# A change to a kernel

A Trainium2 kernel in raw Bass. Each change is traced through the code before it is run; then its result is given, and at the end why.

## The inputs

The reference program's inputs, by name, type and shape:

~~~text
L0_attn_x: float32 [4, 1024, 128]
L0_attn_norm_w: float32 [128]
L0_attn_norm_b: float32 [128]
L0_attn_W_in: float32 [256, 128]
L0_attn_b_in: float32 [256]
L0_attn_A: float32 [256, 16]
L0_attn_B_ssm: float32 [256, 16]
L0_attn_C_ssm: float32 [256, 16]
L0_attn_W_out: float32 [128, 256]
L0_attn_b_out: float32 [128]
L0_ffn_in_proj_w: float32 [384, 128]
L0_ffn_in_proj_b: float32 [384]
L0_ffn_out_proj_w: float32 [128, 128]
L0_ffn_out_proj_b: float32 [128]
L0_ffn_ln1_g: float32 [128]
L0_ffn_ln1_b: float32 [128]
L0_ffn_ln2_g: float32 [128]
L0_ffn_ln2_b: float32 [128]
L0_ffn_w_group: float32 [128, 4]
L0_ffn_b_group: float32 [4]
L0_ffn_w_expert: float32 [4, 128, 2]
L0_ffn_b_expert: float32 [4, 2]
L0_ffn_w1: float32 [8, 128, 256]
L0_ffn_b1: float32 [8, 256]
L0_ffn_w2: float32 [8, 256, 128]
L0_ffn_b2: float32 [8, 128]
L1_attn_W_kv_down: float32 [128, 128]
L1_attn_W_k_up: float32 [128, 128]
L1_attn_W_v_up: float32 [128, 128]
L1_attn_W_q: float32 [128, 128]
L1_attn_W_q_rope: float32 [128, 32]
L1_attn_W_k_rope: float32 [128, 32]
L1_attn_W_o: float32 [128, 128]
L1_ffn_ln1_w: float32 [128]
L1_ffn_ln1_b: float32 [128]
L1_ffn_w_qkv: float32 [128, 384]
L1_ffn_w_proj: float32 [128, 128]
L1_ffn_ln2_w: float32 [128]
L1_ffn_ln2_b: float32 [128]
L1_ffn_gate_w: float32 [128, 8]
L1_ffn_gate_b: float32 [8]
L1_ffn_w1: float32 [8, 128, 512]
L1_ffn_w2: float32 [8, 512, 128]
~~~

## The kernel

This version passes the check below. Parts that the changes do not touch are left out, as marked.

~~~python
from contextlib import ExitStack
import numpy as np
import concourse.bass as bass
from concourse import mybir
F32 = mybir.dt.float32
BF16 = mybir.dt.bfloat16
ACT = mybir.ActivationFunctionType
ALU = mybir.AluOpType
AX = mybir.AxisListType
B, S, D = 4, 1024, 128
NT = 32
TB = 8
H, HD = 16, 8
UNITS = B * H
EPS = 1e-5
NEG = -1.0e30
class Tok:
    def __init__(self, eng):
        self.eng, self.need, self.sem, self.val = eng, False, None, 0
class Queues:
    ENG = ("tensor", "scalar", "vector", "gpsimd", "sync")
    def __init__(self, nc, ctx):
        self.nc, self.ctx = nc, ctx
        self.q = {e: [] for e in self.ENG}
        self.last = {e: None for e in self.ENG}
        self.dma_n = {}
        self.dma_sems = {}
        self.dma_open = []
    def op(self, eng, fn, *waits):
        t = Tok(eng)
        self.q[eng].append((self.flat(waits), fn, t))
        self.last[eng] = t
        return t
    def pe(self, fn, *w):
        return self.op("tensor", fn, *w)
    def act(self, fn, *w):
        return self.op("scalar", fn, *w)
    def dve(self, fn, *w):
        return self.op("vector", fn, *w)
    def pool(self, fn, *w):
        return self.op("gpsimd", fn, *w)
    def flat(self, waits):
# ... lines 43 to 50 left out
    def dma(self, stream, dst, src, *waits, eng="sync"):
        n = self.dma_n.get(stream, 0)
        self.dma_n[stream] = n + 1
        if stream not in self.dma_sems:
            self.dma_sems[stream] = self.ctx.enter_context(self.nc.semaphore("d_" + stream))
        t = Tok("dma")
        t.need, t.sem, t.val = True, self.dma_sems[stream], 16 * (n + 1)
        self.q[eng].append((self.flat(waits), lambda e: e.dma_start(dst, src), t))
        self.dma_open.append(t)
        return t
    def barrier(self, *extra):
        ends = [self.last[e] for e in ("tensor", "scalar", "vector", "gpsimd") if self.last[e] is not None]
        for e in self.ENG:
            self.q[e].append((self.flat([ends, extra]), None, None))
        return ends
    def finish(self, toks):
        self.q["sync"].append((self.flat([toks]), None, None))
    def emit(self, block):
        for e in ("tensor", "scalar", "vector", "gpsimd"):
            sem = self.ctx.enter_context(self.nc.semaphore("s_" + e))
# ... lines 71 to 75 left out
        def program(name):
            def run(eng):
                seen = {}
                for waits, fn, t in self.q[name]:
                    best = {}
                    for w in waits:
                        if w.val > best.get(id(w.sem), (None, 0))[1]:
                            best[id(w.sem)] = (w.sem, w.val)
                    for k, (s, v) in best.items():
                        if seen.get(k, 0) < v:
                            eng.wait_ge(s, v)
                            seen[k] = v
                    if fn is None:
                        continue
                    ins = fn(eng)
                    if t.eng == "dma":
                        ins.then_inc(t.sem, 16)
                    elif t.need:
                        ins.then_inc(t.sem, 1)
            return run
        block.tensor(program("tensor"))
# ... lines 97 to 100 left out
class Bank:
    def __init__(self, t):
        self.t, self.free = t, None
def build(nc, ins, out):
    with ExitStack() as ctx:
        q = Queues(nc, ctx)
        def sb(name, shape, dt=F32):
            return ctx.enter_context(nc.sbuf_tensor(name, shape, dt))
        X = sb("X", [128, NT, 128])
        Z = sb("Z", [128, NT, 128])
        W = sb("W", [128, NT, 128])
        ZT = sb("ZT", [128, NT * 128])
        VP = sb("VP", [128, NT, 168])
        PB = sb("PB", [128, 12, 512])
        NB = 4
        RK = sb("RK", [128, NB, 4, 1024], BF16)
        W1 = sb("W1", [128, 8 * 512])
        W2 = sb("W2", [128, 8 * 4 * 128])
        OS = sb("OS", [128, 2, 512])
        WT = sb("WT", [128, 1920])
# ... lines 121 to 123 left out
        bc = sb("bc", [128, 6, 128])
        cols = sb("cols", [128, 40])
        st = sb("st", [128, NT, 6])
        mv = sb("mv", [128, NT, 2])
        rs = sb("rs", [128, 4, NT])
        small = sb("small", [128, 4, 64])
        halves = sb("halves", [128, 8])
        nms = sb("nms", [24, 4, 128], BF16)
        gs = sb("gs", [128, 14, NT * 8])
        ctt = W2[0:8, 2048:3072].rearrange("p (a b) -> p a b", a=2)
        b2s = sb("b2s", [8, 128])
        bank = [Bank(ctx.enter_context(nc.psum_tensor(f"bank{i}", [128, 512], F32))) for i in range(8)]
        QD = nc.dram_tensor("q_parts", (B, 5, 128, 1024), BF16, kind="Internal").ap()
        KD = nc.dram_tensor("k_parts", (B, 5, 128, 1024), BF16, kind="Internal").ap()
        RQD = nc.dram_tensor("rq_parts", (B, 5, 32, 1024), BF16, kind="Internal").ap()
        RKD = nc.dram_tensor("rk_parts", (B, 5, 32, 1024), BF16, kind="Internal").ap()
        def load(stream, dst, src, *w, eng="sync"):
            return q.dma(stream, dst, src, *w, eng=eng)
        xin = ins["x"].rearrange("(t p) d -> p t d", p=128)
        tx = [q.dma("x%d" % b, X[:, 8 * b:8 * b + 8, :], xin[:, 8 * b:8 * b + 8, :]) for b in range(B)]
        t_cols = load("c_cols", cols[:, :], ins["cols"], eng="scalar")
        t_idf = load("c_idf", identf[:, :], ins["identf"], eng="scalar")
        t_idb = load("c_idb", identb[:, :], ins["identb"], eng="scalar")
        t_mask = load("c_mask", maskb[:, :], ins["maskb"], eng="scalar")
        t_bc = load("c_bc", bc[:, :, :], ins["rows"].partition_broadcast(128), eng="scalar")
        wssm = WT[:, 0:1280]
        t_ws = load("c_ws", wssm, ins["w_ssm"], eng="scalar")
        mn = [0]
        def misc():
            mn[0] += 1
            return bank[5 + mn[0] % 3]
        def run(g):
            for _ in g:
                pass
        def merge(first, needed, rate, *others):
            back.extend((g, rate) for g in others)
            n = 0
            for _ in first:
                n += 1
                if needed is not None and n % rate[0] == 0:
                    next(needed, None)
                for g, r in list(back):
                    if n % r[1] == 0 and next(g, back) is back:
                        back.remove((g, r))
            if needed is not None:
                run(needed)
        back = []
        def ln(src, b, dst, out, *w):
            lo, hi = 8 * b, 8 * b + 8
            k = lnk[0] % 2
            lnk[0] += 1
            a = []
            for t in range(lo, hi):
                a.append(q.dve(lambda e, t=t: e.bn_stats(st[:, t, :], src[:, t, :]), *w))
                if t % 4 == 3:
                    yield
            g = [q.dve(lambda e, t=t: e.bn_aggr(mv[:, t, :], st[:, t, :]), a[t - lo]) for t in range(lo, hi)]
            ve, r = rs[:, 0, lo:hi], rs[:, 2, lo:hi]
            t1 = q.pool(lambda e: e.tensor_scalar(ve, mv[:, lo:hi, 1], EPS, None, ALU.add), g[-1], q.last["gpsimd"])
            t_r = q.pool(lambda e: e.tensor_tensor(r, ve, halves[:, :], ALU.pow), t1, t_hv)
            yield
            for t in range(lo, hi):
                z = q.dve(lambda e, t=t: e.tensor_scalar(dst[:, t, :], src[:, t, :], mv[:, t, 0:1], rs[:, 2, t:t + 1],
                                                         ALU.subtract, ALU.mult), t_r)
            out.append(z)
            yield
        lnk = [0]
        def transposed(src, b, t_src, dst, scale=None, bias=None):
            toks = []
            for c in range(2 * b, 2 * b + 2):
                bk = misc()
                for j in range(4):
                    p = q.pe(lambda e, j=j, c=c, bk=bk: e.transpose(bk.t[:, 128 * j:128 * j + 128], src[:, 4 * c + j, :],
                                                                    identf[:, :]), t_src, bk.free, t_idf)
                o = dst[:, 512 * c:512 * c + 512]
                if scale is None:
                    bk.free = q.act(lambda e, o=o, bk=bk: e.activation(o, bk.t[:, :], ACT.Copy), p)
                else:
                    bk.free = q.act(lambda e, o=o, bk=bk: e.activation(o, bk.t[:, :], ACT.Identity, bias=bias,
                                                                       scale=scale), p, t_cols)
                toks.append(bk.free)
            return toks
        t_hv = q.pool(lambda e: e.memset(halves[:, :], -0.5))
        def chain(gens):
            gens = list(gens)
            live = []
            while gens or live:
                if gens:
                    live.append(gens.pop(0))
                for _ in range(3):
                    for g in list(live):
                        if next(g, live) is live:
                            live.remove(g)
        t_ssm_in = []
        def ssm_in(b):
            z, z2 = [], []
            yield from ln(X, b, Z, z, tx[b])
            yield from ln(Z, b, W, z2, z)
            yield
            t_ssm_in.extend(transposed(W, b, z2, ZT, scale=cols[:, 0:1], bias=cols[:, 1:2]))
        chain(ssm_in(b) for b in range(B))
        w_in = wssm[:, 0:256].rearrange("p (c n) -> p c n", c=2)
        a_rep = wssm[:, 256:512].rearrange("p (c n) -> p c n", c=2)
# ... lines 227 to 270 left out
        t_x = []
# ... lines 272 to 277 left out
        for c in range(8):
# ... lines 279 to 285 left out
            xs = X[:, 4 * c:4 * c + 4, :].rearrange("p a b -> p (a b)")
            bk.free = q.dve(lambda e, xs=xs, bk=bk: e.tensor_tensor(xs, xs, bk.t[:, :], ALU.add), p, t_x[b])
            t_x[b] = bk.free
        q.barrier()
        t_vz = q.pool(lambda e: e.memset(VP[:, :, 144:168], 0.0))
        VH = VP[:, :, 0:144].rearrange("p t (h c) -> p t h c", c=9)
        t_vo = q.pool(lambda e: e.memset(VH[:, :, :, 8:9], 1.0))
        lo3 = OS[:, :, :].rearrange("p a b -> p (a b)").bitcast(BF16)[:, 0:1024].rearrange("p (s n) -> p s n", s=2)
        OS2 = PB[:, 10, :]
        class Prep:
            def __init__(self, layer, wq, wk, wv, qb, kb, vb, wrope, t_w):
                self.causal = layer == 1
                self.wq, self.wk, self.wv, self.qb, self.kb, self.vb, self.wrope, self.t_w = wq, wk, wv, qb, kb, vb, wrope, t_w
                self.wr, self.slot_done, self.n, self.t_v = {}, [None, None], 0, None
                if self.causal:
                    self.q_seq, self.k_seq = ((0, 2), (1, 3), (4,)), ((2, 3), (1, 4), (0,))
                else:
                    self.q_seq, self.k_seq = ((0, 3), (1, 4), (2,)), ((0,), (1,), (2,))
            def parts(self, bkk, p, rows, bias, dst, c, extra=None):
                s = self.n % 2
                self.n += 1
                prev = self.slot_done[s]
                x = PB[0:rows, 4 + 3 * s, :]
                r1 = PB[0:rows, 5 + 3 * s, :]
# ... lines 310 to 328 left out
                self.wr.setdefault(b, []).extend(ds)
            def qkv(self, b, t_zt):
                for c in (2 * b, 2 * b + 1):
                    zc = ZT[:, 512 * c:512 * c + 512]
# ... lines 333 to 363 left out
                    for j in range(4):
                        o = VH[:, 4 * c + j, :, 0:8]
                        if vb is None:
                            bkk.free = q.act(lambda e, o=o, i0=i0, j=j: e.activation(o, i0[:, j], ACT.Copy), p, t_vz, t_vo)
                        else:
                            bkk.free = q.dve(lambda e, o=o, i0=i0, j=j: e.tensor_tensor(
                                o, i0[:, j], vb.rearrange("p (h c) -> p h c", c=8), ALU.add), p, t_bc, t_vz, t_vo)
                    self.t_v = bkk.free
                    yield
        def attention(layer, prep):
            causal = layer == 1
            scale = 1.0 / float(np.sqrt(40.0 if causal else 8.0))
            wr, t_v = prep.wr, prep.t_v
            q.barrier(prep.slot_done)
            for bkk in bank:
                bkk.free = None
            M0 = 96
            E0 = 104
            NS = 6 if causal else 8
            def slot(u, k, r0=0, r1=128):
                s = u % NS
                if not causal:
                    return RK[r0:r1, s // 2, 2 * (s % 2) + k, :]
                if s < 4:
                    return RK[r0:r1, s, k, :]
                return W2[r0:r1, 2048 * (s - 4) + 512 * k:2048 * (s - 4) + 512 * k + 512].bitcast(BF16)
            NK = 4 if causal else 2
            t_fill, ones_t = [], []
            for s in range(NS):
                t_fill.append([q.pool(lambda e, s=s, k=k: e.memset(slot(s, k), 0.0)) for k in range(NK)])
                ones_t.append(q.dma("ld%d" % s, slot(s, 1, M0, M0 + 3), ins["ones"], t_fill[s]))
            loaded = {}
            mained = {}
            maxed = {}
            def fetch(u):
                s, b, h = u % NS, u // H, u % H
                r = slice(8 * h, 8 * h + 8)
                w = [t_fill[s], ones_t[s], wr[b], mained.get(u - NS)]
                L = []
                def cp(k, row, src):
                    L.append(q.dma("ld%d" % s, slot(u, k, row, row + src.shape[0] * src.shape[1]), src, w))
                if causal:
                    cp(0, E0, QD[b, 0:3, r, :])
                    cp(1, E0, KD[b, 2:5, r, :])
                    cp(2, E0, QD[b, 2:5, r, :])
                    cp(3, E0, KD[b, 0:3, r, :])
                    if h < NS:
                        cp(0, 0, RQD[b, 0:3])
                        cp(1, 0, RKD[b, 2:5])
                        cp(2, 0, RQD[b, 2:5])
                        cp(3, 0, RKD[b, 0:3])
                else:
                    for i in range(3):
                        cp(0, 24 * i, QD[b, i:i + 3, r, :])
                        cp(1, 24 * i, KD[b, 0:3, r, :])
                if u >= NS:
                    L.append(q.pool(lambda e: e.memset(slot(u, 0, M0, M0 + 3), 0.0), mained[u - NS],
                                    q.last["gpsimd"]))
                loaded[u] = L
            if causal:
                mains = [(kt, hh, qh, max(0, 128 * kt - 512 * qh)) for kt in range(8) for hh in range(2)
                         for qh in range(kt // 4, 2)]
                maxes = [(qt, kh, min(512, 128 * (qt + 1) - 512 * kh)) for qt in range(8) for kh in range(qt // 4 + 1)]
                t_m2 = q.pool(lambda e: e.memset(small[:, 0:2, 0:16], NEG))
            else:
                mains = [(kt, hh, qh, 0) for kt in range(8) for hh in range(2) for qh in range(2)]
                maxes = [(qt, kh, 512) for qt in range(8) for kh in range(2)]
                t_m2 = None
            n, n2 = len(maxes), len(mains)
            assert n2 == 2 * n
            bmain, bmax, bav, bsel = bank[0:3], bank[3:6], bank[6], bank[7]
            t_nm, sent, t_exp, t_av, t_os = {}, {}, {}, {}, {}
            NPB = 12
            def max_step(u, i):
                qt, kh, wd = maxes[i]
                bkk = bmax[(u * n + i) % 3]
                diag = causal and kh == qt // 4
                w = loaded[u] if i == 0 else None
                p = q.pe(lambda e: e.matmul(bkk.t[:, 0:wd], slot(u, 0)[:, 128 * qt:128 * qt + 128],
                                            slot(u, 1)[:, 512 * kh:512 * kh + wd], start=True, stop=not diag), bkk.free, w)
                if diag:
                    p = q.pe(lambda e: e.matmul(bkk.t[:, wd - 128:wd], identb[:, :], maskb[:, 0:128], start=False,
                                                stop=True), t_idb, t_mask)
                m2 = small[:, u % 2, 0:16]
                bkk.free = q.dve(lambda e: e.tensor_reduce(m2[:, 2 * qt + kh:2 * qt + kh + 1], bkk.t[:, 0:wd], AX.X,
                                                           ALU.max), p, t_m2)
                if i == n - 1:
                    maxed[u] = bkk.free
# ... lines 452 to 469 left out
            def main_step(pr, i):
# ... lines 471 to 480 left out
                if causal:
                    p = q.pe(lambda e: e.matmul(bkk.t[:, c0:512], slot(u, 3)[:, ks], slot(u, 2)[:, qs], start=False,
                                                stop=not diag))
                if diag:
                    p = q.pe(lambda e: e.matmul(bkk.t[:, c0:c0 + 128], identb[:, :], maskb[:, 128:256], start=False,
                                                stop=True))
                mained[u] = p
                o = PB[:, g % NPB, c0:512]
                bkk.free = q.act(lambda e: e.activation(o, bkk.t[:, c0:512], ACT.Exp, scale=scale), p,
                                 t_av.get(g - NPB))
                t_exp[g] = bkk.free
            def av_group(gg):
                for g in range(4 * gg, 4 * gg + 4):
                    pr, i = g // n2, g % n2
                    kt, hh, qh, c0 = mains[i]
                    b, h = pr // 8, 2 * (pr % 8) + hh
                    j = 2 * hh + qh
                    p = q.pe(lambda e, g=g, b=b, h=h, kt=kt, c0=c0, j=j, qh=qh: e.matmul(
                        bav.t[32 * j:32 * j + 32, c0:512], VP[:, 8 * b + kt, 9 * h:9 * h + 32], PB[:, g % NPB, c0:512],
                        start=(kt == 0), stop=(kt == (3 + 4 * qh if causal else 7))), t_exp[g], bav.free, t_v, t_vz, t_vo)
                    t_av[g] = p
                if (gg + 1) % (n2 // 4) == 0:
                    pr = (gg + 1) // (n2 // 4) - 1
                    o = OS[:, pr % 2, :]
                    bav.free = q.act(lambda e: e.activation(o, bav.t[:, :], ACT.Copy), p, t_os.get(pr - 2))
                    t_out[pr] = bav.free
            t_out = {}
            def out_turn(pr):
# ... lines 509 to 518 left out
            def out_write(pr, j):
                b, h, qh = pr // 8, 2 * (pr % 8) + j // 2, j % 2
                v = bsel.t[:, :].rearrange("p (c f k) -> p f c k", c=4, k=32)
                rc = small[:, pr % 2, 32:48].rearrange("p (c f) -> p f c", f=4)
                o = W[:, 8 * b + 4 * qh:8 * b + 4 * qh + 4, 8 * h:8 * h + 8]
                bsel.free = q.dve(lambda e: e.tensor_tensor(
                    o, v[:, j, :, 0:8], rc[:, j, :].unsqueeze(2).broadcast_to((128, 4, 8)), ALU.mult), t_rc[pr])
            LEAD = n2 + (14 if causal else 12)
            at = {}
            def plan(t, fn, *a):
                at.setdefault(t, []).append((fn, a))
            for u in range(UNITS):
                end = n * (u + 1) - 1
                plan(-1 if u < NS else LEAD + n2 * ((u - NS) // 2 + 1) + u % 2, fetch, u)
                plan(end + 2, max_end, u)
                plan(end + (7 if causal else 8), max_send, u)
            for pr in range(UNITS // 2):
                done = LEAD + n2 * (pr + 1) - 1 + 4
                plan(done + 2, out_turn, pr)
                plan(done + 3, out_scale, pr)
                for j in range(4):
                    plan(done + 4 + j, out_write, pr, j)
            total = n2 * (UNITS // 2)
            for T in range(-1, LEAD + total + 20):
                if 0 <= T < total:
                    max_step(T // n, T % n)
                g = T - LEAD
                if 0 <= g < total:
                    main_step(g // n2, g % n2)
                if g >= 7 and g % 4 == 3 and g // 4 - 1 < total // 4:
                    av_group(g // 4 - 1)
                for fn, a in at.get(T, ()):
                    fn(*a)
            q.barrier()
            for bkk in bank:
                bkk.free = None
        def project(b, wo, t_w, resid, dst, bias_row):
            t = transposed(W, b, None, ZT)
            yield
            for c in (2 * b, 2 * b + 1):
                bk = misc()
                for j in range(4):
                    k = 4 * c + j
                    p = q.pe(lambda e, bk=bk, j=j, k=k: e.matmul(bk.t[:, 128 * j:128 * j + 128],
                                                                 ZT[:, 128 * k:128 * k + 128], wo, start=True,
                                                                 stop=True), t, bk.free, t_w)
                o = dst[:, 4 * c:4 * c + 4, :]
                r = resid[:, 4 * c:4 * c + 4, :]
                v = bk.t[:, :].rearrange("p (a b) -> p a b", a=4)
                bk.free = q.dve(lambda e, o=o, r=r, v=v: e.tensor_tensor(o, r, v, ALU.add), p)
                last = bk.free
                if bias_row is not None:
                    last = q.dve(lambda e, o=o: e.tensor_tensor(o, o, bc[:, bias_row:bias_row + 1, :].broadcast_to(
                        (128, 4, 128)), ALU.add), bk.free, t_bc)
                yield
            proj[b] = last
        proj = {}
        ccv = gs[:, 0, :].rearrange("p (t k) -> p t k", k=8)
        mo = {"h": 0, "y": 0, "prev": None, "t_y": []}
        accs = {}
        def down(c, e, ht, nf, t_c):
            bk = bank[3 + mo["y"] % 2]
            mo["y"] += 1
            for j in range(4):
                for f in range(nf):
                    k = (e % 2) * nf + f
                    p = q.pe(lambda en, bk=bk, j=j, f=f, k=k, e=e: en.matmul(
                        bk.t[:, 128 * j:128 * j + 128], PB[:, k, 128 * j:128 * j + 128],
                        W2[:, 128 * (e * nf + f):128 * (e * nf + f) + 128], start=(f == 0), stop=(f == nf - 1)),
                        ht, bk.free)
            mo["t_y"].append(p)
            for j in range(4):
                t = 4 * c + j
                o, v = W[:, t, :], bk.t[:, 128 * j:128 * j + 128]
                s = ccv[:, t, e:e + 1]
                if (c, j) not in accs:
                    bk.free = q.dve(lambda en, o=o, v=v, s=s: en.tensor_scalar(o, v, s, None, ALU.mult), p, t_c)
                else:
                    bk.free = q.dve(lambda en, o=o, v=v, s=s: en.scalar_tensor_tensor(
                        out=o, in0=v, scalar=s, in1=o, op0=ALU.mult, op1=ALU.add), p, accs[(c, j)], t_c)
                accs[(c, j)] = bk.free
        def moe(b, nf, func, t_w, t_c, t_zt, has_bias):
            for c in (2 * b, 2 * b + 1):
                for j in range(4):
                    accs.pop((c, j), None)
                for e in range(8):
                    if has_bias and e == 0:
                        bk = misc()
                        for j in range(4):
                            p = q.pe(lambda en, j=j, c=c, bk=bk: en.transpose(bk.t[0:8, 128 * j:128 * j + 128],
                                                                             ccv[:, 4 * c + j, :], identf[:, :]), t_c, bk.free)
                        x = q.act(lambda en, c=c, bk=bk: en.activation(ctt[:, c % 2, :], bk.t[0:8, :], ACT.Copy), p)
                        bk.free = x
                        bk = misc()
                        for j in range(4):
                            p = q.pe(lambda en, j=j, c=c, bk=bk: en.matmul(bk.t[:, 128 * j:128 * j + 128],
                                                                           ctt[:, c % 2, 128 * j:128 * j + 128], b2s[:, :],
                                                                           start=True, stop=True), x, t_w, bk.free)
                        o = W[:, 4 * c:4 * c + 4, :].rearrange("p a b -> p (a b)")
                        bk.free = q.dve(lambda en, o=o, bk=bk: en.tensor_copy(o, bk.t[:, :]), p)
                        for j in range(4):
                            accs[(c, j)] = bk.free
                    ht = []
                    war = mo["t_y"][-1] if mo["t_y"] else None
                    for f in range(nf):
                        bk = bank[mo["h"] % 3]
                        mo["h"] += 1
                        p = q.pe(lambda en, bk=bk, f=f, e=e, c=c: en.matmul(
                            bk.t[:, :], W1[:, 128 * (e * nf + f):128 * (e * nf + f) + 128], ZT[:, 512 * c:512 * c + 512],
                            start=True, stop=True), bk.free, t_w, t_zt)
                        k = (e % 2) * nf + f
                        kw = dict(bias=cols[:, 8 + e * nf + f:9 + e * nf + f]) if has_bias else {}
                        bk.free = q.act(lambda en, bk=bk, k=k, kw=kw: en.activation(PB[:, k, :], bk.t[:, :], func, **kw),
                                        p, war, t_cols)
                        ht.append(bk.free)
                        if f < nf - 1:
                            yield
                    if mo["prev"] is not None:
                        down(*mo["prev"])
                    mo["prev"] = (c, e, ht, nf, t_c)
                    yield
            if b == B - 1:
                down(*mo["prev"])
                mo["prev"] = None
        def dv(fn, *w):
            return q.dve(fn, *w)
        def g3(i, k, b):
            return gs[:, i, 0:NT * k].rearrange("p (t k) -> p t k", k=k)[:, 8 * b:8 * b + 8, :]
# ... lines 647 to 650 left out
        def first_max(lgv, i, k, b, w):
            m, oh, c = g1(i + 1, b), g3(i, k, b), g1(i + 2, b)
            a1 = dv(lambda e: e.tensor_reduce(m, lgv, AX.X, ALU.max), w)
            a2 = dv(lambda e: e.tensor_tensor(oh, lgv, wide(m, k), ALU.is_equal), a1)
            a3 = dv(lambda e: e.tensor_tensor(oh, oh, idx[:, 0:k].unsqueeze(1).broadcast_to((128, 8, k)), ALU.mult), a2, t_idx)
            a4 = dv(lambda e: e.tensor_reduce(c, oh, AX.X, ALU.max), a3)
            return dv(lambda e: e.tensor_tensor(oh, oh, wide(c, k), ALU.is_equal), a4)
# ... lines 658 to 673 left out
        t_wl = load("wl", WT[:, 576:1472], ins["w_l1"])
        t_rt = load("rt", W1[0:64, 2048:4096], ins["rope"])
        t_bc2 = load("bc2", bc[:, 0:1, :], ins["rows2"].partition_broadcast(128))
        WL = WT[:, 576:1920]
        prep0 = Prep(0, WT[:, 0:128], WT[:, 128:256], WT[:, 256:384], cols[:, 4:5], cols[:, 5:6], bc[:, 1, :], None, t_w0)
        def norm_qkv(b, prep, w):
            z = []
            yield from ln(X, b, Z, z, w)
            yield
            t = transposed(Z, b, z, ZT)
            yield
            yield from prep.qkv(b, t)
        def norm2_qkv(b, prep, w):
            z, z2 = [], []
            yield from ln(X, b, Z, z, w)
            yield from ln(Z, b, W, z2, z)
            yield
            t = transposed(W, b, z2, ZT, scale=cols[:, 24:25], bias=cols[:, 25:26])
            yield
            yield from prep.qkv(b, t)
        chain(norm_qkv(b, prep0, t_x[b]) for b in range(B))
        attention(0, prep0)
        bkf = misc()
        p = q.pe(lambda e: e.matmul(bkf.t[:, 0:320], WL[:, 0:128], WL[:, 128:448], start=True, stop=True), t_wl, bkf.free)
        WF = WL[:, 896:1216]
        f1_ = q.act(lambda e: e.activation(WF, bkf.t[:, 0:320], ACT.Copy), p)
        bkf.free = f1_
        rp0, rp1 = WL[:, 1216:1280], WL[:, 1280:1344]
        f2 = [q.dve(lambda e: e.tensor_copy(rp0[:, 0:32], WL[:, 576:608]), t_wl),
              q.dve(lambda e: e.tensor_copy(rp0[:, 32:64], WF[:, 256:288]), f1_),
              q.dve(lambda e: e.tensor_copy(rp1[:, 0:32], WL[:, 608:640]), t_wl),
              q.dve(lambda e: e.tensor_copy(rp1[:, 32:64], WF[:, 288:320]), f1_)]
        prep1 = Prep(1, WL[:, 448:576], WF[:, 0:128], WF[:, 128:256], cols[:, 6:7], cols[:, 6:7], None, (rp0, rp1),
                     [t_wl, f1_, f2, t_rt])
        lg = PB[:, 11, 0:384].rearrange("p (t k) -> p t k", k=12)
        t_gate, t_yt = {}, {}
        def before0(b):
            yield from project(b, WT[:, 384:512], t_w0, Z, Z, 2)
            z = []
            yield from ln(Z, b, Z, z, proj[b])
            zs = Z[:, 8 * b:8 * b + 8, :]
            p1 = q.pool(lambda e: e.tensor_tensor(zs, zs, bc[:, 3:4, :].broadcast_to((128, 8, 128)), ALU.mult), z, t_bc)
            p2 = q.pool(lambda e: e.tensor_tensor(zs, zs, bc[:, 4:5, :].broadcast_to((128, 8, 128)), ALU.add), p1)
            for _ in range(5):
                yield
            t_yt[b] = transposed(Z, b, p2, ZT)
            yield
            lb = lg[:, 8 * b:8 * b + 8, :]
            a = logits(b, WT[:, 512:524], 12, t_yt[b], lb, 0)
            yield
            lgv = lb[:, :, 0:4]
            t_oh = first_max(lgv, 1, 4, b, a)
            gx, gsum = g3(4, 4, b), g1(5, b)
            a = dv(lambda e: e.tensor_tensor(gx, lgv, wide(g1(2, b), 4), ALU.subtract), t_oh)
            a_e = q.act(lambda e: e.activation(gx, gx, ACT.Exp), a)
            l0, l1 = lb[:, :, 4:8], lb[:, :, 8:12]
            em, x0, x1, f1, es = (g3(i, 4, b) for i in (6, 7, 8, 9, 10))
            b1 = dv(lambda e: e.tensor_tensor(em, l0, l1, ALU.max), a)
            b2 = dv(lambda e: e.tensor_tensor(x0, l0, em, ALU.subtract), b1)
            b3 = dv(lambda e: e.tensor_tensor(x1, l1, em, ALU.subtract), b1)
            b4 = q.act(lambda e: e.activation(x0, x0, ACT.Exp), b2)
            b5 = q.act(lambda e: e.activation(x1, x1, ACT.Exp), b3)
            b6 = dv(lambda e: e.tensor_tensor(f1, l1, l0, ALU.is_gt), a)
            a = dv(lambda e: e.tensor_reduce(gsum, gx, AX.X, ALU.add), a_e)
            b7 = dv(lambda e: e.tensor_tensor(es, x0, x1, ALU.add), b4, b5)
            yield
            b8 = dv(lambda e: e.tensor_tensor(es, es, wide(gsum, 4), ALU.mult), b7, a)
            b9 = dv(lambda e: e.reciprocal(es, es), b8)
            b10 = dv(lambda e: e.tensor_tensor(es, es, g3(1, 4, b), ALU.mult), b9)
            cc = gs[:, 0, :].rearrange("p (t g k) -> p t g k", g=4, k=2)[:, 8 * b:8 * b + 8]
            b11 = dv(lambda e: e.tensor_tensor(cc[:, :, :, 1], es, f1, ALU.mult), b10, b6)
            t_gate[b] = dv(lambda e: e.tensor_tensor(cc[:, :, :, 0], es, cc[:, :, :, 1], ALU.subtract), b11)
            yield
        def after0(b):
            zs = Z[:, 8 * b:8 * b + 8, :]
            ws = W[:, 8 * b:8 * b + 8, :]
            xs = X[:, 8 * b:8 * b + 8, :]
            yield
            a = dv(lambda e: e.tensor_tensor(zs, zs, ws, ALU.add), [accs[(c, j)] for c in (2 * b, 2 * b + 1) for j in range(4)])
            yield
            z = []
            yield from ln(Z, b, Z, z, a)
            p1 = q.pool(lambda e: e.tensor_tensor(zs, zs, bc[:, 5:6, :].broadcast_to((128, 8, 128)), ALU.mult), z)
            p2 = q.pool(lambda e: e.tensor_tensor(xs, xs, zs, ALU.add), p1)
            p3 = q.pool(lambda e: e.tensor_tensor(xs, xs, bc[:, 0:1, :].broadcast_to((128, 8, 128)), ALU.add), p2, t_bc2)
            yield
            yield
            yield from norm_qkv(b, prep1, p3)
        def moe0(b):
            return moe(b, 2, ACT.Relu, t_m0, t_gate[b], t_yt[b], True)
        run(before0(0))
        rate = (2, 2)
        merge(moe0(0), before0(1), rate)
        merge(moe0(1), before0(2), rate, after0(0))
        merge(moe0(2), before0(3), rate, after0(1))
        merge(moe0(3), None, rate, after0(2))
        while back:
            run(back.pop(0)[0])
        run(after0(3))
        attention(1, prep1)
        t_w3 = load("w3", WT[:, 0:520], ins["w_l2"])
        t_m3 = [load("m", W1[:, :], ins["L1w1"]), load("m", W2[:, :], ins["L1w2"])]
        prep2 = Prep(2, WT[:, 0:128], WT[:, 128:256], WT[:, 256:384], cols[:, 6:7], cols[:, 6:7], None, None, t_w3)
        def between(b):
            yield from project(b, WL[:, 640:768], t_wl, X, X, None)
            yield from norm2_qkv(b, prep2, proj[b])
        chain(between(b) for b in range(B))
        attention(2, prep2)
        t_xr, t_od = {}, []
        od = out.rearrange("(t p) d -> p t d", p=128)
        def before1(b):
            yield from project(b, WT[:, 384:512], t_w3, Z, Z, None)
            z = []
            yield from ln(Z, b, W, z, proj[b])
            zs, xs = Z[:, 8 * b:8 * b + 8, :], X[:, 8 * b:8 * b + 8, :]
            t_xr[b] = q.pool(lambda e: e.tensor_tensor(xs, xs, zs, ALU.add), proj[b])
            yield
            yield
            yield
            t_yt[b] = transposed(W, b, z, ZT, scale=cols[:, 26:27], bias=cols[:, 27:28])
            yield
            l8 = g3(7, 8, b)
            a = logits(b, WT[:, 512:520], 8, t_yt[b], l8, 12)
            yield
            t_oh = first_max(l8, 1, 8, b, a)
            t_gate[b] = dv(lambda e: e.tensor_copy(g3(0, 8, b), g3(1, 8, b)), t_oh)
            yield
        def after1(b):
            yield
            for c in (2 * b, 2 * b + 1):
                xs = X[:, 4 * c:4 * c + 4, :]
                a = dv(lambda e, xs=xs, c=c: e.tensor_tensor(xs, xs, W[:, 4 * c:4 * c + 4, :], ALU.add),
                       [accs[(c, j)] for j in range(4)], t_xr[b])
                q.dma("o", od[:, 4 * c:4 * c + 4, :], xs, a)
                yield
        def moe1(b):
            return moe(b, 4, ACT.Gelu_apprx_tanh, t_m3, t_gate[b], t_yt[b], False)
        run(before1(0))
        rate = (3, 3)
        merge(moe1(0), before1(1), rate)
        merge(moe1(1), before1(2), rate, after1(0))
        merge(moe1(2), before1(3), rate, after1(1))
        merge(moe1(3), None, rate, after1(2))
        run(after1(3))
        q.finish([t for t in q.dma_open])
        block = ctx.enter_context(nc.Block())
        q.emit(block)
def kernel(**I):
# ... lines 822 to 827 left out
    I = {k: _np.asarray(v) for k, v in I.items()}
# ... lines 829 to 838 left out
    cols = [I["L0_attn_norm_w"][:, None], I["L0_attn_norm_b"][:, None],
            I["L0_attn_b_in"][0:128, None], I["L0_attn_b_in"][128:256, None],
            I["L0_ffn_in_proj_b"][0:128, None], I["L0_ffn_in_proj_b"][128:256, None], z1, z1,
            I["L0_ffn_b1"].reshape(16, 128).T,
            I["L1_ffn_ln1_w"][:, None], I["L1_ffn_ln1_b"][:, None], I["L1_ffn_ln2_w"][:, None], I["L1_ffn_ln2_b"][:, None]]
    cols = _np.concatenate(cols, axis=1)
    cols = _np.concatenate([cols, _np.zeros((128, 40 - cols.shape[1]), f32)], axis=1)
# ... lines 846 to 859 left out
    w_l2 = _np.concatenate([I["L1_ffn_w_qkv"], I["L1_ffn_w_proj"], I["L1_ffn_gate_w"]], axis=1)
# ... lines 861 to 880 left out
    for name, a in arrays.items():
        a = _np.ascontiguousarray(a)
        feed[f"in_{name}"] = a
        aps[name] = nc.dram_tensor(f"in_{name}", a.shape, _mybir.dt.from_np(a.dtype), kind="ExternalInput").ap()
    out = nc.dram_tensor("out_0", (B * S, D), F32, kind="ExternalOutput").ap()
# ... lines 886 to 889 left out
~~~

## The check

Each version is built for the chip and then run in the instruction-level simulator with its race detector on. The run must end, and the outputs must be finite and agree with the reference within bounds. A version can fail by a data race, a semaphore race, a deadlock, NaN or inf, wrong values, a read of memory that it has not written, or a refusal by the build. The simulator fills memory that was never written with NaN and refuses most reads of bytes that still belong to an earlier tile.

## Change 1, to the kernel above

~~~diff
--- before.py
+++ after.py
@@ -9,7 +9,7 @@
 AX = mybir.AxisListType
 B, S, D = 4, 1024, 128
 NT = 32
-TB = 8
+PIECES = (10, 9, 10)
 H, HD = 16, 8
 UNITS = B * H
 EPS = 1e-5
@@ -130,7 +130,7 @@
         halves = sb("halves", [128, 8])
         nms = sb("nms", [24, 4, 128], BF16)
         gs = sb("gs", [128, 14, NT * 8])
-        ctt = W2[0:8, 2048:3072].rearrange("p (a b) -> p a b", a=2)
+        ctt = PB[0:8, 11, :]
         b2s = sb("b2s", [8, 128])
         bank = [Bank(ctx.enter_context(nc.psum_tensor(f"bank{i}", [128, 512], F32))) for i in range(8)]
         QD = nc.dram_tensor("q_parts", (B, 5, 128, 1024), BF16, kind="Internal").ap()
@@ -151,7 +151,7 @@
         mn = [0]
         def misc():
             mn[0] += 1
-            return bank[5 + mn[0] % 3]
+            return bank[3 + mn[0] % 3]
         def run(g):
             for _ in g:
                 pass
@@ -292,11 +292,14 @@
         t_vo = q.pool(lambda e: e.memset(VH[:, :, :, 8:9], 1.0))
         lo3 = OS[:, :, :].rearrange("p a b -> p (a b)").bitcast(BF16)[:, 0:1024].rearrange("p (s n) -> p s n", s=2)
         OS2 = PB[:, 10, :]
+        ended = [None]
+        outs_done = {}
+        preps = {}
         class Prep:
             def __init__(self, layer, wq, wk, wv, qb, kb, vb, wrope, t_w):
                 self.causal = layer == 1
                 self.wq, self.wk, self.wv, self.qb, self.kb, self.vb, self.wrope, self.t_w = wq, wk, wv, qb, kb, vb, wrope, t_w
-                self.wr, self.slot_done, self.n, self.t_v = {}, [None, None], 0, None
+                self.wr, self.slot_done, self.n, self.t_v = {}, [ended[-1], ended[-1]], 0, None
                 if self.causal:
                     self.q_seq, self.k_seq = ((0, 2), (1, 3), (4,)), ((2, 3), (1, 4), (0,))
                 else:
@@ -370,44 +373,36 @@
                                 o, i0[:, j], vb.rearrange("p (h c) -> p h c", c=8), ALU.add), p, t_bc, t_vz, t_vo)
                     self.t_v = bkk.free
                     yield
-        def attention(layer, prep):
-            causal = layer == 1
-            scale = 1.0 / float(np.sqrt(40.0 if causal else 8.0))
-            wr, t_v = prep.wr, prep.t_v
-            q.barrier(prep.slot_done)
-            for bkk in bank:
-                bkk.free = None
-            M0 = 96
-            E0 = 104
-            NS = 6 if causal else 8
-            def slot(u, k, r0=0, r1=128):
-                s = u % NS
-                if not causal:
+        class Rings:
+            def __init__(self, prep, used):
+                self.prep, self.used, self.loaded, self.mained = prep, used, {}, {}
+                self.NS = 6 if prep.causal else 8
+                self.t_fill, self.ones_t = [], []
+            def slot(self, u, k, r0=0, r1=128):
+                s = u % self.NS
+                if not self.prep.causal:
                     return RK[r0:r1, s // 2, 2 * (s % 2) + k, :]
                 if s < 4:
                     return RK[r0:r1, s, k, :]
                 return W2[r0:r1, 2048 * (s - 4) + 512 * k:2048 * (s - 4) + 512 * k + 512].bitcast(BF16)
-            NK = 4 if causal else 2
-            t_fill, ones_t = [], []
-            for s in range(NS):
-                t_fill.append([q.pool(lambda e, s=s, k=k: e.memset(slot(s, k), 0.0)) for k in range(NK)])
-                ones_t.append(q.dma("ld%d" % s, slot(s, 1, M0, M0 + 3), ins["ones"], t_fill[s]))
-            loaded = {}
-            mained = {}
-            maxed = {}
-            def fetch(u):
-                s, b, h = u % NS, u // H, u % H
+            def fill(self):
+                for s in range(self.NS):
+                    self.t_fill.append([q.pool(lambda e, s=s, k=k: e.memset(self.slot(s, k), 0.0), self.used)
+                                        for k in range(4 if self.prep.causal else 2)])
+                    self.ones_t.append(q.dma("ld%d" % s, self.slot(s, 1, M0, M0 + 3), ins["ones"], self.t_fill[s]))
+            def fetch(self, u):
+                s, b, h = u % self.NS, u // H, u % H
                 r = slice(8 * h, 8 * h + 8)
-                w = [t_fill[s], ones_t[s], wr[b], mained.get(u - NS)]
+                w = [self.t_fill[s], self.ones_t[s], self.prep.wr[b], self.mained.get(u - self.NS)]
                 L = []
                 def cp(k, row, src):
-                    L.append(q.dma("ld%d" % s, slot(u, k, row, row + src.shape[0] * src.shape[1]), src, w))
-                if causal:
+                    L.append(q.dma("ld%d" % s, self.slot(u, k, row, row + src.shape[0] * src.shape[1]), src, w))
+                if self.prep.causal:
                     cp(0, E0, QD[b, 0:3, r, :])
                     cp(1, E0, KD[b, 2:5, r, :])
                     cp(2, E0, QD[b, 2:5, r, :])
                     cp(3, E0, KD[b, 0:3, r, :])
-                    if h < NS:
+                    if h < self.NS:
                         cp(0, 0, RQD[b, 0:3])
                         cp(1, 0, RKD[b, 2:5])
                         cp(2, 0, RQD[b, 2:5])
@@ -416,15 +411,25 @@
                     for i in range(3):
                         cp(0, 24 * i, QD[b, i:i + 3, r, :])
                         cp(1, 24 * i, KD[b, 0:3, r, :])
-                if u >= NS:
-                    L.append(q.pool(lambda e: e.memset(slot(u, 0, M0, M0 + 3), 0.0), mained[u - NS],
+                if u >= self.NS:
+                    L.append(q.pool(lambda e: e.memset(self.slot(u, 0, M0, M0 + 3), 0.0), self.mained[u - self.NS],
                                     q.last["gpsimd"]))
-                loaded[u] = L
+                self.loaded[u] = L
+            def first(self):
+                for u in range(self.NS):
+                    self.fetch(u)
+        M0 = 96
+        E0 = 104
+        def attention(rings, side, then, pieces):
+            prep = rings.prep
+            causal = prep.causal
+            scale = 1.0 / float(np.sqrt(40.0 if causal else 8.0))
+            NS, slot, loaded, mained = rings.NS, rings.slot, rings.loaded, rings.mained
             if causal:
                 mains = [(kt, hh, qh, max(0, 128 * kt - 512 * qh)) for kt in range(8) for hh in range(2)
                          for qh in range(kt // 4, 2)]
                 maxes = [(qt, kh, min(512, 128 * (qt + 1) - 512 * kh)) for qt in range(8) for kh in range(qt // 4 + 1)]
-                t_m2 = q.pool(lambda e: e.memset(small[:, 0:2, 0:16], NEG))
+                t_m2 = q.pool(lambda e: e.memset(small[:, 0:2, 0:16], NEG), q.last["vector"])
             else:
                 mains = [(kt, hh, qh, 0) for kt in range(8) for hh in range(2) for qh in range(2)]
                 maxes = [(qt, kh, 512) for qt in range(8) for kh in range(2)]
@@ -432,7 +437,7 @@
             n, n2 = len(maxes), len(mains)
             assert n2 == 2 * n
             bmain, bmax, bav, bsel = bank[0:3], bank[3:6], bank[6], bank[7]
-            t_nm, sent, t_exp, t_av, t_os = {}, {}, {}, {}, {}
+            t_nm, sent, t_exp, t_av, t_os, maxed = {}, {}, {}, {}, {}, {}
             NPB = 12
             def max_step(u, i):
                 qt, kh, wd = maxes[i]
@@ -487,7 +492,7 @@
                 mained[u] = p
                 o = PB[:, g % NPB, c0:512]
                 bkk.free = q.act(lambda e: e.activation(o, bkk.t[:, c0:512], ACT.Exp, scale=scale), p,
-                                 t_av.get(g - NPB))
+                                 t_av.get(g - NPB), prep.slot_done)
                 t_exp[g] = bkk.free
             def av_group(gg):
                 for g in range(4 * gg, 4 * gg + 4):
@@ -497,7 +502,7 @@
                     j = 2 * hh + qh
                     p = q.pe(lambda e, g=g, b=b, h=h, kt=kt, c0=c0, j=j, qh=qh: e.matmul(
                         bav.t[32 * j:32 * j + 32, c0:512], VP[:, 8 * b + kt, 9 * h:9 * h + 32], PB[:, g % NPB, c0:512],
-                        start=(kt == 0), stop=(kt == (3 + 4 * qh if causal else 7))), t_exp[g], bav.free, t_v, t_vz, t_vo)
+                        start=(kt == 0), stop=(kt == (3 + 4 * qh if causal else 7))), t_exp[g], bav.free, prep.t_v, t_vz, t_vo)
                     t_av[g] = p
                 if (gg + 1) % (n2 // 4) == 0:
                     pr = (gg + 1) // (n2 // 4) - 1
@@ -523,13 +528,15 @@
                 o = W[:, 8 * b + 4 * qh:8 * b + 4 * qh + 4, 8 * h:8 * h + 8]
                 bsel.free = q.dve(lambda e: e.tensor_tensor(
                     o, v[:, j, :, 0:8], rc[:, j, :].unsqueeze(2).broadcast_to((128, 4, 8)), ALU.mult), t_rc[pr])
+                outs_done[b] = bsel.free
             LEAD = n2 + (14 if causal else 12)
             at = {}
             def plan(t, fn, *a):
                 at.setdefault(t, []).append((fn, a))
             for u in range(UNITS):
                 end = n * (u + 1) - 1
-                plan(-1 if u < NS else LEAD + n2 * ((u - NS) // 2 + 1) + u % 2, fetch, u)
+                if u >= NS:
+                    plan(LEAD + n2 * ((u - NS) // 2 + 1) + u % 2, rings.fetch, u)
                 plan(end + 2, max_end, u)
                 plan(end + (7 if causal else 8), max_send, u)
             for pr in range(UNITS // 2):
@@ -540,6 +547,13 @@
                     plan(done + 4 + j, out_write, pr, j)
             total = n2 * (UNITS // 2)
             for T in range(-1, LEAD + total + 20):
+                if T >= 0 and T % 2 == 0 and T < LEAD:
+                    next(side, None)
+                if T == LEAD - 1:
+                    run(side)
+                if T > total and T % 5 == 0 and pieces:
+                    next(then)
+                    pieces -= 1
                 if 0 <= T < total:
                     max_step(T // n, T % n)
                 g = T - LEAD
@@ -549,11 +563,9 @@
                     av_group(g // 4 - 1)
                 for fn, a in at.get(T, ()):
                     fn(*a)
-            q.barrier()
-            for bkk in bank:
-                bkk.free = None
+            ended.append([t_av[total - 1], t_os[UNITS // 2 - 1]])
         def project(b, wo, t_w, resid, dst, bias_row):
-            t = transposed(W, b, None, ZT)
+            t = transposed(W, b, outs_done[b], ZT)
             yield
             for c in (2 * b, 2 * b + 1):
                 bk = misc()
@@ -577,7 +589,7 @@
         mo = {"h": 0, "y": 0, "prev": None, "t_y": []}
         accs = {}
         def down(c, e, ht, nf, t_c):
-            bk = bank[3 + mo["y"] % 2]
+            bk = bank[6 + mo["y"] % 2]
             mo["y"] += 1
             for j in range(4):
                 for f in range(nf):
@@ -607,12 +619,12 @@
                         for j in range(4):
                             p = q.pe(lambda en, j=j, c=c, bk=bk: en.transpose(bk.t[0:8, 128 * j:128 * j + 128],
                                                                              ccv[:, 4 * c + j, :], identf[:, :]), t_c, bk.free)
-                        x = q.act(lambda en, c=c, bk=bk: en.activation(ctt[:, c % 2, :], bk.t[0:8, :], ACT.Copy), p)
+                        x = q.act(lambda en, c=c, bk=bk: en.activation(ctt, bk.t[0:8, :], ACT.Copy), p)
                         bk.free = x
                         bk = misc()
                         for j in range(4):
                             p = q.pe(lambda en, j=j, c=c, bk=bk: en.matmul(bk.t[:, 128 * j:128 * j + 128],
-                                                                           ctt[:, c % 2, 128 * j:128 * j + 128], b2s[:, :],
+                                                                           ctt[:, 128 * j:128 * j + 128], b2s[:, :],
                                                                            start=True, stop=True), x, t_w, bk.free)
                         o = W[:, 4 * c:4 * c + 4, :].rearrange("p a b -> p (a b)")
                         bk.free = q.dve(lambda en, o=o, bk=bk: en.tensor_copy(o, bk.t[:, :]), p)
@@ -683,16 +695,14 @@
             t = transposed(Z, b, z, ZT)
             yield
             yield from prep.qkv(b, t)
-        def norm2_qkv(b, prep, w):
+        def norm2_qkv(b, w):
             z, z2 = [], []
             yield from ln(X, b, Z, z, w)
             yield from ln(Z, b, W, z2, z)
             yield
             t = transposed(W, b, z2, ZT, scale=cols[:, 24:25], bias=cols[:, 25:26])
             yield
-            yield from prep.qkv(b, t)
-        chain(norm_qkv(b, prep0, t_x[b]) for b in range(B))
-        attention(0, prep0)
+            yield from preps[2].qkv(b, t)
         bkf = misc()
         p = q.pe(lambda e: e.matmul(bkf.t[:, 0:320], WL[:, 0:128], WL[:, 128:448], start=True, stop=True), t_wl, bkf.free)
         WF = WL[:, 896:1216]
@@ -703,9 +713,7 @@
               q.dve(lambda e: e.tensor_copy(rp0[:, 32:64], WF[:, 256:288]), f1_),
               q.dve(lambda e: e.tensor_copy(rp1[:, 0:32], WL[:, 608:640]), t_wl),
               q.dve(lambda e: e.tensor_copy(rp1[:, 32:64], WF[:, 288:320]), f1_)]
-        prep1 = Prep(1, WL[:, 448:576], WF[:, 0:128], WF[:, 128:256], cols[:, 6:7], cols[:, 6:7], None, (rp0, rp1),
-                     [t_wl, f1_, f2, t_rt])
-        lg = PB[:, 11, 0:384].rearrange("p (t k) -> p t k", k=12)
+        lg = gs[:, 11:13, :].rearrange("p a b -> p (a b)")[:, 0:384].rearrange("p (t k) -> p t k", k=12)
         t_gate, t_yt = {}, {}
         def before0(b):
             yield from project(b, WT[:, 384:512], t_w0, Z, Z, 2)
@@ -744,6 +752,16 @@
             b11 = dv(lambda e: e.tensor_tensor(cc[:, :, :, 1], es, f1, ALU.mult), b10, b6)
             t_gate[b] = dv(lambda e: e.tensor_tensor(cc[:, :, :, 0], es, cc[:, :, :, 1], ALU.subtract), b11)
             yield
+        rings = Rings(prep0, None)
+        rings.fill()
+        chain(norm_qkv(b, prep0, t_x[b]) for b in range(B - 1))
+        rings.first()
+        mb0 = before0(0)
+        attention(rings, norm_qkv(B - 1, prep0, t_x[B - 1]), mb0, PIECES[0])
+        prep1 = Prep(1, WL[:, 448:576], WF[:, 0:128], WF[:, 128:256], cols[:, 6:7], cols[:, 6:7], None, (rp0, rp1),
+                     [t_wl, f1_, f2, t_rt])
+        rings = Rings(prep1, ended[-1])
+        mo["t_y"].append(ended[-1][0])
         def after0(b):
             zs = Z[:, 8 * b:8 * b + 8, :]
             ws = W[:, 8 * b:8 * b + 8, :]
@@ -761,24 +779,31 @@
             yield from norm_qkv(b, prep1, p3)
         def moe0(b):
             return moe(b, 2, ACT.Relu, t_m0, t_gate[b], t_yt[b], True)
-        run(before0(0))
+        run(mb0)
         rate = (2, 2)
         merge(moe0(0), before0(1), rate)
         merge(moe0(1), before0(2), rate, after0(0))
+        rings.fill()
         merge(moe0(2), before0(3), rate, after0(1))
+        rings.first()
         merge(moe0(3), None, rate, after0(2))
-        while back:
-            run(back.pop(0)[0])
-        run(after0(3))
-        attention(1, prep1)
-        t_w3 = load("w3", WT[:, 0:520], ins["w_l2"])
-        t_m3 = [load("m", W1[:, :], ins["L1w1"]), load("m", W2[:, :], ins["L1w2"])]
-        prep2 = Prep(2, WT[:, 0:128], WT[:, 128:256], WT[:, 256:384], cols[:, 6:7], cols[:, 6:7], None, None, t_w3)
+        def rest():
+            while back:
+                yield from back.pop(0)[0]
+            yield from after0(3)
         def between(b):
             yield from project(b, WL[:, 640:768], t_wl, X, X, None)
-            yield from norm2_qkv(b, prep2, proj[b])
-        chain(between(b) for b in range(B))
-        attention(2, prep2)
+            yield from norm2_qkv(b, proj[b])
+        bt0 = between(0)
+        attention(rings, rest(), bt0, PIECES[1])
+        used = [ended[-1], q.last["vector"]]
+        t_w3 = load("w3", WT[:, 0:520], ins["w_l2"], used)
+        t_m3 = [load("m", W1[:, :], ins["L1w1"], used), load("m", W2[:, :], ins["L1w2"], used)]
+        preps[2] = prep2 = Prep(2, WT[:, 0:128], WT[:, 128:256], WT[:, 256:384], cols[:, 6:7], cols[:, 6:7], None, None, t_w3)
+        rings = Rings(prep2, ended[-1])
+        rings.fill()
+        chain([bt0] + [between(b) for b in range(1, B - 1)])
+        rings.first()
         t_xr, t_od = {}, []
         od = out.rearrange("(t p) d -> p t d", p=128)
         def before1(b):
@@ -798,6 +823,9 @@
             t_oh = first_max(l8, 1, 8, b, a)
             t_gate[b] = dv(lambda e: e.tensor_copy(g3(0, 8, b), g3(1, 8, b)), t_oh)
             yield
+        mb1 = before1(0)
+        attention(rings, between(B - 1), mb1, PIECES[2])
+        mo["t_y"].append(ended[-1][0])
         def after1(b):
             yield
             for c in (2 * b, 2 * b + 1):
@@ -808,7 +836,7 @@
                 yield
         def moe1(b):
             return moe(b, 4, ACT.Gelu_apprx_tanh, t_m3, t_gate[b], t_yt[b], False)
-        run(before1(0))
+        run(mb1)
         rate = (3, 3)
         merge(moe1(0), before1(1), rate)
         merge(moe1(1), before1(2), rate, after1(0))
~~~

### Trace

**1. The diff, hunk by hunk.**
- `TB` goes, `PIECES = (10, 9, 10)` comes.
- `ctt` moves from `W2[0:8, 2048:3072]` (two halves) to `PB[0:8, 11, :]` (one).
- `misc()` moves from banks 5, 6, 7 to banks 3, 4, 5.
- `ended`, `outs_done` and `preps` are added. `slot_done` starts from `ended[-1]`.
- `attention`'s slots, fill and fetch become class `Rings`; the opening barrier goes; the fill waits only on `self.used`.
- `t_m2` waits on the last vector op. The exp waits on `prep.slot_done`, and the av matmul on `prep.t_v`.
- `attention` steps the generators `side` and `then`. Its closing barrier goes, and `ended` gets the last av and OS tokens.
- `project` waits on `outs_done[b]`. `down` moves from banks 3, 4 to banks 6, 7.
- `lg` moves from `PB[:, 11, 0:384]` to `gs` rows 11 and 12.
- The schedule changes: `rings.fill()` and `rings.first()` for layer 1 now run between the `moe0` merges, and the layer 2 loads wait on `used`.

**2. Banks.** Can a side generator collide with max steps in banks 3 to 5? Both use the same `Bank` objects. `max_step` waits on `bkk.free` and replaces it, and `transposed` does the same inside one call with no yield between its write and its evacuation. `then` starts only at T > total, when no max step is left. In the MoE phase, up uses banks 0 to 2, misc 3 to 5, down 6 and 7. The `free` tokens are kept across phases, so down's first use of bank 6 waits for the last `bav` copy. `qkv`, `parts` and `logits` are partly or wholly left out, so whether any of them holds a bank over a yield cannot be seen.

**3. Trip counts.** In layer 0, n2 = 32, n = 16, LEAD = 44 and total = 1024. T runs to 1087, so the multiples of 5 are 1025 to 1085: 13 chances for 10 pieces. In layer 1, n2 = 24, n = 12, LEAD = 38 and total = 768. T runs to 825, giving 770 to 825: 12 chances for 9. The nine pieces of `between(0)` are 3 yields of `project`, 4 of the first `ln` and 2 of the second, so `preps[2]` is not read before it is set. `run(side)` at T = LEAD − 1 completes `prep.wr[3]`, `prep.t_v` and `slot_done` before the first main step.

**4. `ctt` with one buffer.** Can chunk c + 1's copy overwrite `ctt` while chunk c's matmuls read it? The copy waits on `p`, a PE transpose queued after those matmuls. The Trainium skill's TensorE page states that matmuls complete in program order, so `p` covers them. Against the attention reads of `PB[:, 11]`, the same PE order holds. `moe0` uses PB slots 0 to 3, and the visible lines of `parts` start at 4 + 3s. This closes as far as the printed lines go.

**5. `lg` in `gs`.** The printed routing uses rows 0 to 10, and row 10 (`es`) is below 11. 384 columns fit in 512. What `logits` itself touches is left out.

**6. `nms` and `small` across layers.** The barrier used to cover them. Layer 1's first max result follows PE matmuls queued behind layer 0's mains, which use the sent maxima. The exact waits are in left-out lines. `t_m2` has the last vector op as its wait, and the printed writer of columns 0 to 15 is vector. No fault shows here.

**7. What layer 1's fill writes.** Layer 1 is causal, so `self.NS = 6`. Slots 0 to 3 lie in `RK`. For s = 4, k = 0..3 the address is `W2[..., 2048 * (s - 4) + 512 * k : ... + 512]`, which is W2 columns 0–511, 512–1023, 1024–1535 and 1536–2047. For s = 5 it is 2048–4095. `fill` runs `e.memset(self.slot(s, k), 0.0)` on gpsimd over all 128 partitions.

**8. Who still needs W2 columns 0 to 2047?** `down` reads `W2[:, 128 * (e * nf + f):128 * (e * nf + f) + 128]`. `moe0` calls `moe(b, 2, ...)`, so nf = 2. First trip e = 0, f = 0: columns 0–127. Middle trip e = 4, f = 0: 1024–1151. Last e = 7, f = 1: 1920–2047. These are exactly slot 4. Moving `ctt` clears slot 5's columns only. Previously this fill came inside `attention(1, prep1)`, after all four MoE batches and behind `q.barrier(prep.slot_done)`.

**9. Is the fill ordered with those reads?** The new order is `merge(moe0(1), ...)`, `rings.fill()`, `merge(moe0(2), ...)`, `rings.first()`, `merge(moe0(3), ...)`. The memset waits are `self.used`, set by `Rings(prep1, ended[-1])`: the last av matmul and OS token of layer 0's attention. Neither follows any `down`. Do earlier gpsimd ops order it? The pool queue ahead holds the `ln` and scaling ops of `before0(2)` and `after0(0)`, so the memset may be later than some of batch 0's reads. Nothing makes it wait for batch 2's reads, which are traced after it.

**10. Do batch 2's reads wait for the memset instead?** `down`'s PE matmul waits on `ht` and `bk.free`. `ht` leads to `t_m0`, `t_zt = t_yt[2]` and PE work. `t_yt[2]` comes from `p2` of `before0(2)`, queued on gpsimd before the fill. So the first `down` calls of batch 2 (c = 4, e = 0, columns 0–255) have no edge either way with the slot 4 memset. An engine write and a PE read of the same SBUF bytes are unordered: a race. Later batch 3 is held behind pool work queued after the fill (`p2` of `before0(3)`), so it is ordered after the memset and reads zeros, or the slot 4 rows that `rings.first()` brings in, as weights. That is also a value fault.

**11. Could a later line restore the weights?** The only printed later load into W2 is `load("m", W2[:, :], ins["L1w2"], used)`, after attention 1. None repairs batches 2 and 3.

**12. Remaining places.** Layer 2's loads into W1, W2 and WT wait on `used`, which includes the last av of attention 1; that PE matmul follows the slot reads. Layer 2's slots are all in `RK`, so its fill does not meet `moe1`'s W2. `project`'s read of W is tied to `outs_done[b]`.

**13. Weighing.** The memset of slot 4 over live `L0` down-projection weights is certain from the printed index expressions. The missing order with batch 2's reads is met while that phase runs, before outputs are compared. Wrong values would follow in batches 2 and 3 but rank second. With the race detector on, the forecast is a data race on W2 between the gpsimd memset and the PE's `down` matmuls.

Verdict before the run: it fails with a data race (chance of passing: 3 in 100).

### Result

The version failed with a data race.

~~~text
RaceCondition: Single-core race (core 0)
WRITE(W2) without proper synchronization with prior op READ(W2) which is PE instruction #3818, but this WRITE is only synchronized with PE instructions through #3809.
Prior Instruction I-6222 :  PE Matmult out=[dt.float32@bank6_set+384:[[512, 128], [1, 128]]] in=[dt.float32@W2_set+512:[[4096, 128], [1, 128]], dt.float32@PB_set+384:[[6144, 128], [1, 128]]] start_tensor_calc=True stop_tensor_calc=False tile_size=(128, 128) tile_position=(0, 0) 
Current Instruction I-38395 :  PL Memset out=[dt.bfloat16@W2_set+1024:[[8192, 128], [1, 1024]]] mode=Const constant=0  update:S[s_gpsimd]++1
~~~

## Trying a fix

Steps 8 to 10 found this. The Memset at `W2_set+1024` in bfloat16 is slot 4, k = 1, fp32 columns 512–1023. The prior Matmult at `W2_set+512` is `down` with e = 2, f = 0: PE #3818, while the memset is synchronized only through #3809.

~~~diff
--- before.py
+++ after.py
@@ -385,8 +385,8 @@
                 if s < 4:
                     return RK[r0:r1, s, k, :]
-                return W2[r0:r1, 2048 * (s - 4) + 512 * k:2048 * (s - 4) + 512 * k + 512].bitcast(BF16)
-            def fill(self):
-                for s in range(self.NS):
-                    self.t_fill.append([q.pool(lambda e, s=s, k=k: e.memset(self.slot(s, k), 0.0), self.used)
+                return W2[r0:r1, 2048 * (5 - s) + 512 * k:2048 * (5 - s) + 512 * k + 512].bitcast(BF16)
+            def fill(self, lo=0, hi=None, *w):
+                for s in range(lo, hi or self.NS):
+                    self.t_fill.append([q.pool(lambda e, s=s, k=k: e.memset(self.slot(s, k), 0.0), self.used, *w)
                                         for k in range(4 if self.prep.causal else 2)])
                     self.ones_t.append(q.dma("ld%d" % s, self.slot(s, 1, M0, M0 + 3), ins["ones"], self.t_fill[s]))
@@ -416,6 +416,6 @@
                                     q.last["gpsimd"]))
                 self.loaded[u] = L
-            def first(self):
-                for u in range(self.NS):
+            def first(self, lo=0, hi=None):
+                for u in range(lo, hi or self.NS):
                     self.fetch(u)
         M0 = 96
@@ -784,8 +784,10 @@
         merge(moe0(0), before0(1), rate)
         merge(moe0(1), before0(2), rate, after0(0))
-        rings.fill()
+        rings.fill(0, 5)
         merge(moe0(2), before0(3), rate, after0(1))
-        rings.first()
+        rings.first(0, 5)
         merge(moe0(3), None, rate, after0(2))
+        rings.fill(5, 6, mo["t_y"][-1])
+        rings.first(5, 6)
         def rest():
             while back:
~~~

Slots 0 to 4 are still prepared early, slot 4 now in W2 columns 2048–4095, which the printed `moe0` lines never touch. Slot 5 takes columns 0–2047 and waits for the last `down` matmul, so every weight read precedes its memset and loads. All waits point backwards in the trace, so no deadlock arises. The risks are left-out uses of upper W2, and `wr[0]` being incomplete at the early fetch. Chance of passing: 70 in 100.

The patched version passed the check.

The run confirms that delaying the half of W2 with live weights closes the race; the patched version was not run on a chip. It cures the fault. Only slot 5's early fill and fetch are given up; slots 0 to 4 keep theirs. The pass showed no fault from the two risks in the forecast, upper W2 and `wr[0]`, but their lines are left out, so the printed code alone does not rule them out. No further place needs mending in the printed lines.

## Why change 1 failed

Rule, from the code: a memset over shared columns must be ordered after the last read that needs their old contents. The token in `self.used` was made before `moe0` began, so it covers none of its `down` matmuls. In the original kernel, `q.barrier(prep.slot_done)` stood before the fill. By the Trainium skill's TensorE page, matmuls complete in program order, so the last `down` covers all earlier ones.

A chip would be harmed too (not run): engines run in parallel, and batch 3 would read overwritten weights.

The trace in hindsight. Steps 7 to 10 decided it: the slot 4 columns, the `down` columns, and `self.used` following no `down`.

Step 9, "may be later than some of batch 0's reads", is too weak: `after0(0)` waits on all `accs` of batch 0 before Pool work queued ahead of the fill, so all of them are ordered. The step omits batch 1.

Step 13, "The missing order with batch 2's reads is met", likely names the wrong reads. The last Pool wait before the fill is likely in the second `ln` of `after0(0)`, at the 22nd yield of `moe0(1)`, which follows the e = 1 `down` of chunk 3. Two up matmuls and seven of the next `down` fill the gap of nine in the message. So the reported read is likely batch 1, chunk 3. Batch 2's first reads are unordered as well.

The value fault in batches 2 and 3 was never reached by a run, since the race stopped it. The counts in steps 3, 7 and 8 hold.

Steps 2, 4, 5 and 6 leaned partly on left-out lines. The patched version keeps the bank, `ctt`, `lg` and `t_m2` lines as the change wrote them, and it passed.

To carry over. When a buffer fill moves ahead of a removed barrier, map each slot to its columns and list every read that needs the old contents, traced before or after the new place. The fill must come after the last of them in the trace and be ordered behind it, by its own wait or by a chain of others.
